# Running total of the propagation layers: engine placement and its semaphores

A Trainium2 kernel in raw Bass, reviewed for correctness before it was run.

## The reference

~~~python
import numpy as np
import jax
import jax.numpy as jnp
def _softmax(x, axis=-1):
    return jax.nn.softmax(x, axis=axis)
def _gelu(x):
    return jax.nn.gelu(x, approximate=True)
def _silu(x):
    return jax.nn.silu(x)
def _sigmoid(x):
    return jax.nn.sigmoid(x)
def _layernorm(x, axis=-1, eps=1e-05):
    m = jnp.mean(x, axis=axis, keepdims=True)
    v = jnp.var(x, axis=axis, keepdims=True)
    return (x - m) / jnp.sqrt(v + eps)
def _scatter_add(tgt, idx, src, axis=0):
    return tgt.at[idx].add(src)
def _segment_sum(src, seg, n):
    return jax.ops.segment_sum(src, seg, n)
kernel_name = 'mk_rec_standalone_d1_rec_r8_f56a24'
def setup_inputs(seed: int=0):
    np.random.seed(seed)
    _w = jnp.asarray
    def _rec_inputs():
        import jax
        import jax.numpy as jnp
        _rk = jax.random.key(seed)
        r_users = jax.random.randint(jax.random.fold_in(_rk, 1), (1024,), 19, 49991, jnp.int32)
        return r_users
    r_users = _rec_inputs()
    def _L0_rec_setup():
        import jax, jax.numpy as jnp
        import numpy as np
        NUM_USERS = 6250
        NUM_ITEMS = 12500
        N_NODES = NUM_USERS + NUM_ITEMS
        NNZ = 250000
        LATENT = 64
        MINI = 16
        N_LAYERS = 3
        BATCH = 1024
        def _propagate(all_emb, rows, cols, vals):
            acc = all_emb
            x = all_emb
            for _ in range(N_LAYERS):
                x = jax.ops.segment_sum(vals[:, None] * x[cols], rows, num_segments=N_NODES)
                acc = acc + x
            return acc / (N_LAYERS + 1)
        def _upsample_nearest(x):
            idx = jnp.arange(LATENT) * MINI // LATENT
            return x[:, idx]
        key = jax.random.key(seed)
        ks = jax.random.split(key, 10)
        return {'emb_user': 0.1 * jax.random.normal(ks[0], (NUM_USERS, LATENT), jnp.float32), 'emb_item': 0.1 * jax.random.normal(ks[1], (NUM_ITEMS, LATENT), jnp.float32), 'bias_user': jnp.zeros((NUM_USERS, 1), jnp.float32), 'bias_item': jnp.zeros((NUM_ITEMS, 1), jnp.float32), 'mm_emb_user': 0.1 * jax.random.normal(ks[2], (NUM_USERS, MINI), jnp.float32), 'mm_emb_item': 0.1 * jax.random.normal(ks[3], (NUM_ITEMS, MINI), jnp.float32), 'graph_vals': jax.random.uniform(ks[4], (NNZ,), jnp.float32) / 32.0, 'users': jax.random.randint(ks[5], (BATCH,), 0, NUM_USERS, jnp.int32), 'graph_rows': jax.random.randint(ks[6], (NNZ,), 0, N_NODES, jnp.int32), 'graph_cols': jax.random.randint(ks[7], (NNZ,), 0, N_NODES, jnp.int32)}
    _L0_rec_all = _L0_rec_setup()
    _L0_rec_in = {k: v for k, v in _L0_rec_all.items() if k in ('emb_user', 'emb_item', 'bias_user', 'bias_item', 'mm_emb_user', 'mm_emb_item', 'graph_vals', 'graph_rows', 'graph_cols')}
    del _L0_rec_all
    return {'r_users': r_users, 'L0_rec_emb_user': _L0_rec_in['emb_user'], 'L0_rec_emb_item': _L0_rec_in['emb_item'], 'L0_rec_bias_user': _L0_rec_in['bias_user'], 'L0_rec_bias_item': _L0_rec_in['bias_item'], 'L0_rec_mm_emb_user': _L0_rec_in['mm_emb_user'], 'L0_rec_mm_emb_item': _L0_rec_in['mm_emb_item'], 'L0_rec_graph_vals': _L0_rec_in['graph_vals'], 'L0_rec_graph_rows': _L0_rec_in['graph_rows'], 'L0_rec_graph_cols': _L0_rec_in['graph_cols']}
def reference(r_users, L0_rec_emb_user, L0_rec_emb_item, L0_rec_bias_user, L0_rec_bias_item, L0_rec_mm_emb_user, L0_rec_mm_emb_item, L0_rec_graph_vals, L0_rec_graph_rows, L0_rec_graph_cols):
    import jax
    import jax.numpy as jnp
    def _L0_rec_ref(emb_user, emb_item, bias_user, bias_item, mm_emb_user, mm_emb_item, graph_vals, users, graph_rows, graph_cols):
        import jax, jax.numpy as jnp
        import numpy as np
        NUM_USERS = 6250
        NUM_ITEMS = 12500
        N_NODES = NUM_USERS + NUM_ITEMS
        NNZ = 250000
        LATENT = 64
        MINI = 16
        N_LAYERS = 3
        BATCH = 1024
        def _propagate(all_emb, rows, cols, vals):
            acc = all_emb
            x = all_emb
            for _ in range(N_LAYERS):
                x = jax.ops.segment_sum(vals[:, None] * x[cols], rows, num_segments=N_NODES)
                acc = acc + x
            return acc / (N_LAYERS + 1)
        def _upsample_nearest(x):
            idx = jnp.arange(LATENT) * MINI // LATENT
            return x[:, idx]
        all_emb = jnp.concatenate([emb_user, emb_item], axis=0)
        light_out = _propagate(all_emb, graph_rows, graph_cols, graph_vals)
        all_users, all_items = (light_out[:NUM_USERS], light_out[NUM_USERS:])
        mm_all = jnp.concatenate([mm_emb_user, mm_emb_item], axis=0)
        mm_out = _propagate(mm_all, graph_rows, graph_cols, graph_vals)
        mm_users, mm_items = (mm_out[:NUM_USERS], mm_out[NUM_USERS:])
        users_emb = all_users[users] + _upsample_nearest(mm_users[users])
        items_emb = all_items + _upsample_nearest(mm_items)
        rating = users_emb @ items_emb.T
        rating = rating + bias_user[users] + bias_item.T
        return jax.nn.sigmoid(rating)
    y = _L0_rec_ref(L0_rec_emb_user, L0_rec_emb_item, L0_rec_bias_user, L0_rec_bias_item, L0_rec_mm_emb_user, L0_rec_mm_emb_item, L0_rec_graph_vals, r_users, L0_rec_graph_rows, L0_rec_graph_cols)
    return y
_drawn_inputs = setup_inputs
def setup_inputs(seed=0):
    import zlib
    import numpy as np
    out = dict(_drawn_inputs(seed))
    spreads = {'L0_rec_bias_user': (0.0, 0.44), 'L0_rec_bias_item': (0.0, 0.1)}
    factors = {'L0_rec_emb_user': 8.0,
     'L0_rec_emb_item': 8.0,
     'L0_rec_mm_emb_user': 8.0,
     'L0_rec_mm_emb_item': 8.0,
     'L0_rec_graph_vals': 8.0}
    for name, (base, spread) in spreads.items():
        noise = np.random.default_rng([zlib.crc32(name.encode()), seed]).standard_normal(out[name].shape)
        drawn = base * np.exp(spread * noise) if base else spread * noise
        out[name] = jnp.asarray(drawn.astype(out[name].dtype))
    for name, factor in factors.items():
        out[name] = (out[name] * factor).astype(out[name].dtype)
    return out
~~~

## The kernel before

This version passed the check below.

Parts that the change does not touch are left out, as marked.

~~~python
import itertools
from contextlib import ExitStack
import concourse.bass as bass
from concourse import mybir
FP32 = mybir.dt.float32
BF16 = mybir.dt.bfloat16
I32 = mybir.dt.int32
U16 = mybir.dt.uint16
U8 = mybir.dt.uint8
ALU = mybir.AluOpType
ACT = mybir.ActivationFunctionType
AX = mybir.AxisListType
P = 128
USERS, ITEMS, F, MINI = 6250, 12500, 64, 16
NODES = USERS + ITEMS
NNZ = 250000
BATCH = 1024
LAYERS = 3
TILES = -(-NODES // P)
LOG_N = 18
WIDE = (1 << LOG_N) // P
LOG_WIDE = LOG_N - 7
T = 1960
LAST_E = NNZ - (P - 1) * T
EVEN_P = (P - 1) // 16 * 16
FILL_ROW = 255 * P
LIFT = 24
SENTINEL = -float(1 << 100)
SUPERS = -(-TILES // 2)
BLOCK = 4
CHUNK = P * BLOCK
RUNS = TILES + 2
PAD = BLOCK - 1
PER_SUPER = PAD * (RUNS - 1) + CHUNK - 1
REAL = -(-(NNZ + SUPERS * PER_SUPER) // CHUNK)
DUMMIES = REAL * CHUNK - NNZ
EXTRA = DUMMIES - SUPERS * PER_SUPER
NEVER = 1.0e6
HALF = 64
ROWS_M = 3 * HALF
MWIDE = 16 * ROWS_M
CHUNKS_M = 4 * ROWS_M
SKIP = CHUNKS_M - REAL
CH0 = SKIP // 4 * 4
CHUNKS = CHUNKS_M - CH0
BODIES = CHUNKS // 16
REST = CHUNKS - BODIES * 16
HALVES = 2 * BODIES + 1
HALF_LOADS = [HALVES, HALVES - 1]
SENT_ROWS = [16 * (8 * BODIES + REST), 16 * 8 * BODIES]
DUOS = CHUNKS // 2
P0 = CH0 // 4
B_FIRST = (2 * HALF * 1024 - DUMMIES) // WIDE
B_EDGE = 2 * HALF * 1024 - DUMMIES - B_FIRST * WIDE
B_LEN = (HALF - B_FIRST) * WIDE
assert CH0 % 4 == 0 and REST == 4 and 0 < B_EDGE < WIDE
OFFSET = (SKIP - CH0) * P
RAISE = 1 << 17
SPARE = CHUNKS * P + 1
MARKS = SUPERS * (RUNS + 1)
MARK_COLS = -(-MARKS // P)
MARK_FIRST, ROW_FIRST, ROW_NEXT, DEST_AT = 10, 114, 119, 124
PIECE_P = [(P0, HALF, HALF + P0), (HALF, 2 * HALF, 0), (2 * HALF, ROWS_M, 2 * HALF)]
UB = 64
MOST_BLOCKS = (NNZ + SUPERS * (PAD * TILES + PAD)) // BLOCK
UNITS = -(-(MOST_BLOCKS + TILES * UB) // UB)
IU = 8
ITERS = -(-UNITS // IU)
ITERS += ITERS % 2
GOTS = 4
LOADS = [-(-(ITERS - g) // GOTS) for g in range(GOTS)]
UNITS = ITERS * IU
assert (ITERS - 2) % GOTS == 0
UCOLS = -(-UNITS // P)
POSTS = UNITS * UB
PARTS = 3
ROW = PARTS * BLOCK * F // 2 + BLOCK // 2
HROW = ROW // 2
assert POSTS % P == 0 and (POSTS // P) % 4 == 0
HG = 14
PAIRS = HG // 2
HIST = T // HG
assert HIST * HG == T and HIST % 2 == 0
VALUES = TILES + 1
PASSES = [(k, [j for j in range(k - 1, -1, -1) if j >= 7] if k > LOG_WIDE else [],
           [j for j in range(k - 1, -1, -1) if j < 7 or k <= LOG_WIDE]) for k in range(1, LOG_N + 1)]
PLACE_ONE = {9: 0, 10: 1, 0: 2, 1: 3, 2: 4, 3: 5, 4: 6, 5: 7, 6: 8, 7: 9, 8: 10}
PLACE_TWO = {16: 0, 17: 1, 11: 2, 12: 3, 13: 4, 14: 5, 15: 6, 9: 7, 10: 8, 7: 9, 8: 10}
STEPS, TURN = [], {}
# ... lines 90 to 95 left out
SORT_STEPS = len(STEPS)
TURNED = [sum(t <= n for t in TURN) for n in range(SORT_STEPS + 1)]
AT = [(n + TURNED[n]) % 2 for n in range(SORT_STEPS + 1)]
OWN_MASK = [t + 1 for t in TURN]
SUBS = [n - sum(m < n for m in OWN_MASK) for n in range(SORT_STEPS + 1)]
WITHIN = {2: 0, 3: 1, 4: 2, 5: 3, 6: 4, 7: 5, 8: 6, 0: 7, 1: 8}
UTILES = -(-USERS // P)
U_LANES = USERS - (UTILES - 1) * P
I_FIRST = UTILES * P - USERS
I_TILES = (NODES // P) - UTILES
I_LAST = NODES - (NODES // P) * P
SIDE = ITEMS // 2
SIDE_TILES = [(USERS + a * SIDE) // P for a in range(2)]
SIDE_LANES = [USERS + a * SIDE - t * P for a, t in enumerate(SIDE_TILES)]
SIDE_TURNS = SIDE_TILES[1] - SIDE_TILES[0] + 1
GROUPS = [(q, min(q + 4, SIDE_TURNS)) for q in range(0, SIDE_TURNS, 4)]
PIECES = [(0, 24), (24, SIDE_TURNS)]
TOT_DONE = 1 + 2 * len(PIECES)
assert SIDE_TILES[1] + SIDE_TURNS == TILES
SPLIT = 21
SPLITS = TILES // SPLIT
assert SPLITS * SPLIT == TILES
XT = PARTS * F
NB = 500
MT = BATCH // P
RATINGS = [(c, min(NB, SIDE - c)) for c in range(0, SIDE, NB)]
def build(nc, users, emb_u, emb_i, bias_u, bias_i, mm_u, mm_i, vals, rows, cols, out):
    lanes_d = nc.dram_tensor("lanes_d", [1, CHUNKS_M * CHUNK], BF16)
    dummies_d = nc.dram_tensor("dummies_d", [1, B_LEN], I32)
    marks_at = nc.dram_tensor("marks_at", [1, MARK_COLS * P], I32)
    marks_value = nc.dram_tensor("marks_value", [1, MARK_COLS * P], FP32)
    places = nc.dram_tensor("places", [SPARE + MARK_COLS * P, 1], FP32)
    lasts_d = nc.dram_tensor("lasts_d", [1, P], FP32)
    carry_d = nc.dram_tensor("carry_d", [1, P], FP32)
    dest_d = nc.dram_tensor("dest_d", [1, CHUNKS * P], I32)
    posts = nc.dram_tensor("posts", [POSTS + CHUNKS * P, ROW], FP32)
    unit_map = nc.dram_tensor("unit_map", [P, UCOLS], I32)
    user_rows = nc.dram_tensor("user_rows", [P * UTILES, F], FP32)
    out_v = out.rearrange("(p m) (a n) -> p m a n", m=MT, a=2)
    posts_flat = posts.rearrange("r w -> (r w)")
    with ExitStack() as ctx:
        def sb(name, shape, dt):
            return ctx.enter_context(nc.sbuf_tensor(name, shape, dt))
        def sem(name):
            return ctx.enter_context(nc.semaphore(name))
# ... lines 141 to 169 left out
        W = RUNS + 1
# ... lines 171 to 259 left out
        psum = ctx.enter_context(nc.psum_tensor("psum", [P, 8, 512], FP32))
# ... lines 261 to 396 left out
        MSTEPS_HIGH = [16, 15, 14, 13, 12, 11, 10, 9]
        MSTEPS_LOW = [8, 7, 6, 5, 4, 3, 2, 1, 0]
        TURNS = 2 * (LOG_N - LOG_WIDE)
        KEY_SORTED = SORT_STEPS + 4 * TURNS
        KEY_M1 = KEY_SORTED + 6
        KEY_HIGH = KEY_M1 + 2 + len(MSTEPS_HIGH)
        KEY_M2 = KEY_HIGH + 6
        KEY_LOW = KEY_M2 + len(MSTEPS_LOW)
        KEY_M3 = KEY_LOW + 6
        LOAD_HIGH = SORT_STEPS + 2 + len(MSTEPS_HIGH)
        LOAD_LOW = LOAD_HIGH + len(MSTEPS_LOW)
# ... lines 408 to 413 left out
        AT_SORTED = AT[SORT_STEPS]
        SUBS_SORTED = SUBS[SORT_STEPS] - SORT_STEPS - 2
        MASKS_SORTED = SUBS[SORT_STEPS]
        AT_M1 = 1 - AT_SORTED
        AT_HIGH = (AT_M1 + 1 + len(MSTEPS_HIGH)) % 2
        AT_M2 = 1 - AT_HIGH
        AT_LOW = (AT_M2 + len(MSTEPS_LOW)) % 2
        AT_M3 = 1 - AT_LOW
        MERGES = [(SORT_STEPS + 2 + q, j, 2, KEY_M1 + 2 + q, (AT_M1 + 1 + q) % 2) for q, j in enumerate(MSTEPS_HIGH)]
        MERGES += [(LOAD_HIGH + q, j, 1, KEY_M2 + q, (AT_M2 + q) % 2) for q, j in enumerate(MSTEPS_LOW)]
        AHEADS = SORT_STEPS + 1 + len(MSTEPS_HIGH) + len(MSTEPS_LOW)
        block = ctx.enter_context(nc.Block())
        @block.sync
        def _(sp):
# ... lines 428 to 487 left out
            for a, b, s in ((0, HALF, HALF), (HALF, 2 * HALF, 0)):
                sp.dma_start(by_row[a:b, :], lanes_b[s:s + HALF, 0:WIDE]).then_inc(s_lanesd, 16)
            for h in range(2):
                sp.dma_start(by_row[P:ROWS_M, h * 1024:(h + 1) * 1024], lanes_b[h * HALF:(h + 1) * HALF, WIDE:MWIDE]).then_inc(s_lanesd, 16)
            sp.wait_ge(s_lanesd, 64)
            sp.wait_ge(s_decoded, 1)
            for layer in range(LAYERS):
                done = layer * CHUNKS
                if layer:
                    sp.wait_ge(s_unit, layer * ITERS + GOTS)
                def lanes(i, h, n):
                    for b in range(n // 4):
# ... lines 500 to 532 left out
        def _(act):
# ... lines 534 to 538 left out
            def ahead(n):
                if n:
                    act.wait_ge(s_load, n)
                else:
                    act.wait_ge(s_vals, 48)
                    act.wait_ge(s_blank, 4)
# ... lines 545 to 562 left out
            for n in range(SORT_STEPS):
# ... lines 564 to 567 left out
                ahead(n)
                if n + 1 < SORT_STEPS and n + 1 not in OWN_MASK:
                    mask_of(n + 1)
            act.wait_ge(s_load, SORT_STEPS)
# ... lines 572 to 601 left out
            for b in range(6):
                act.wait_ge(s_turned, TN_M3 + 6 + b + 1)
                nc.scalar.activation(loads[AT_M3][:, b * 512:(b + 1) * 512], psum[:, 6 + b % 2, :], ACT.Copy).then_inc(s_lturn, 1)
            act.wait_ge(s_decoded, 1)
            act.wait_ge(s_x0, 1)
            act.wait_ge(s_zeroed, 64)
            def cast_one(layer, q):
                a, b = q * SPLIT, (q + 1) * SPLIT
                nc.scalar.activation(xparts[:, a:b, 0, :], new3[:, a:b, :], ACT.Copy).then_inc(s_x1, 1)
            def cast_two(layer, q):
                a, b = q * SPLIT, (q + 1) * SPLIT
                act.wait_ge(s_xr, layer * SPLITS + q + 1)
                nc.scalar.activation(xparts[:, a:b, 1, :], rest[q % 2], ACT.Copy).then_inc(s_x2, 1)
            for layer in range(LAYERS):
                done = layer * CHUNKS
                if layer:
                    act.wait_ge(s_add, layer * ITERS + 2)
                cast_one(layer, 0)
                for q in range(SPLITS):
                    if q + 1 < SPLITS:
                        cast_one(layer, q + 1)
                    cast_two(layer, q)
                def refill(i, h, first, n):
                    if layer or not first:
                        act.wait_ge(s_scat[h], i * 128 + layer * SENT_ROWS[h])
                    at = bass.ds(i * 16 + h * 8, n)
                    nc.scalar.activation(dring[:, h, 0:n], dest_m[:, at], ACT.Copy)
                    nc.scalar.activation(msg_lanes[:, h * 16:h * 16 + 2 * n, :], lanes_m[:, at, :].rearrange("p s (a e) -> p (s a) e", e=2), ACT.Copy)
                def take_apart(i, first, pairs=8):
                    for d in range(pairs):
                        s = d % 2
                        if d % 4 == 0:
                            refill(i, d // 4, first, min(8, 2 * pairs - 2 * d))
                        act.wait_ge(s_scaled, i * 8 + (layer * DUOS + d + 5))
                        nc.scalar.activation(msg_parts[:, 0, 4 * d:4 * d + 4, :], scaled_high[s], ACT.Copy).then_inc(s_high, 1)
                        for k, scale in enumerate((2.0 ** -15, 2.0 ** -23)):
                            last = nc.scalar.activation(digits[s][:, k, :], scaled_byte[s][k], ACT.Copy, scale=scale)
                        last.then_inc(s_digits, 1)
                act.wait_ge(s_x3, (layer + 1) * SPLITS)
                take_apart(0, True)
                with act.Fori(1, BODIES) as i:
                    take_apart(i, False)
                take_apart(BODIES, False, REST // 2)
                def copy_lanes(i, g):
                    act.wait_ge(s_got[g], i * 16 + (layer * LOADS[g] + 1) * 16)
                    nc.scalar.activation(lanes_c[g], lanes_t[g], ACT.Copy).then_inc(s_laned, 1)
                with act.Fori(0, ITERS // GOTS) as i:
                    for g in range(GOTS):
                        copy_lanes(i, g)
                for g in range(ITERS % GOTS):
                    copy_lanes(ITERS // GOTS, g)
            for g in range(len(GROUPS)):
                act.wait_ge(s_turns, g + 1)
# ... lines 655 to 659 left out
            for j, (c, w) in enumerate(RATINGS):
                for m in range(MT):
                    act.wait_ge(s_biased, j * MT + m + 1)
                    nc.scalar.activation(rated[:, m, :, 0:w], rated[:, m, :, 0:w], ACT.Sigmoid,
                                         bias=who_bias[:, m:m + 1]).then_inc(s_sig, 1)
        @block.gpsimd
        def _(pool):
            pool.iota(iota_i[:, :], pattern=[[1, RUNS]], base=0, channel_multiplier=0).then_inc(s_const, 1)
            pool.iota(lane_i[:, :], pattern=[[1, 1]], base=0, channel_multiplier=1).then_inc(s_const, 1)
            pool.iota(unit_no[:, :], pattern=[[1, UCOLS]], base=0, channel_multiplier=UCOLS).then_inc(s_const, 1)
            pool.iota(nom_i[:, 0:RUNS], pattern=[[PAD, RUNS]], base=0, channel_multiplier=PER_SUPER).then_inc(s_const, 1)
            pool.iota(nom_i[:, RUNS:RUNS + 1], pattern=[[1, 1]], base=PER_SUPER, channel_multiplier=PER_SUPER).then_inc(s_const, 1)
            pool.iota(each_i, pattern=[[1, PER_SUPER]], base=0, channel_multiplier=PER_SUPER).then_inc(s_const, 1)
            pool.iota(run_i.rearrange("p (r e) -> p r e", e=PAD), pattern=[[1, RUNS - 1], [0, PAD]], base=256 * (1 + LIFT),
                      channel_multiplier=256).then_inc(s_const, 1)
            pool.memset(edge_f, SENTINEL).then_inc(s_const, 1)
            pool.memset(blank, 0.0).then_inc(s_const, 1)
            def greater_of(n):
                k, j, way = STEPS[n]
                low, high = pair(keys[AT[n]], j, way)
                if n:
                    pool.wait_ge(s_key, n + 4 * TURNED[n])
                if j == k - 1 and k <= LOG_WIDE:
                    pool.wait_ge(s_flipped, k)
                if SUBS[n] >= 2:
                    pool.wait_ge(s_mask, SUBS[n] - 1)
                nc.gpsimd.tensor_tensor(greater[SUBS[n] % 2].rearrange("p (a c) -> p a c", c=low[0].shape[2]), low[0], high[0],
                                        ALU.subtract).then_inc(s_greater, 1)
            for n in range(SORT_STEPS):
                if n not in OWN_MASK:
                    greater_of(n)
                if n == MARK_FIRST - 1:
                    pool.iota(order_i, pattern=[[1, CHUNKS]], base=-OFFSET - RAISE, channel_multiplier=CHUNKS).then_inc(s_orders, 1)
                    pool.wait_ge(s_noplaces, 16)
                    pool.wait_ge(s_tabin, 32)
                k = n - MARK_FIRST
                if 0 <= k < MARK_COLS:
                    pool.indirect_dma_start(
                        out=places[:, :], out_offset=bass.IndirectOffsetOnAxis(ap=spot_i[:, k:k + 1], axis=0),
                        in_=spot_v[:, k:k + 1], in_offset=None).then_inc(s_placed, 16)
            for n, j, way, keyed, at in MERGES:
                low, high = merged(keys[at], j, way)
                pool.wait_ge(s_key, keyed)
                pool.wait_ge(s_mask, n - 2 - SORT_STEPS + MASKS_SORTED + 1)
                done = 0
                for a, b in zip(low, high):
                    size = a.shape[1] * a.shape[2]
                    last = nc.gpsimd.tensor_tensor(greater_m[n % 2][:, done:done + size].rearrange("p (a c) -> p a c", c=a.shape[2]), a, b, ALU.subtract)
                    done += size
                last.then_inc(s_greater, 1)
            pool.wait_ge(s_zeroed, 64)
            for layer in range(LAYERS):
                done = layer * CHUNKS
                def scatter(i, chunks):
                    for n in range(chunks):
                        h, c = n // 8, n % 8
                        if n % 2 == 0:
                            pool.wait_ge(s_msg, i * 8 + (layer * DUOS + n // 2 + 1))
                        pool.sem_inc(s_pace, 1)
                        pool.indirect_dma_start(
                            out=posts[:, :], out_offset=bass.IndirectOffsetOnAxis(ap=dring[:, h, c:c + 1], axis=0),
                            in_=msg[:, n, :], in_offset=None).then_inc(s_scat[h], 16)
                with pool.Fori(0, BODIES) as i:
                    scatter(i, 16)
                scatter(BODIES, REST)
                pool.wait_ge(s_taken, (layer + 1) * SPLITS)
                pool.memset(new[:, :], 0.0).then_inc(s_clean, 1)
            pool.wait_ge(s_whoidx, 1)
            for m in range(MT):
                pool.indirect_dma_start(
                    out=who_bias[:, m:m + 1], out_offset=None, in_=bias_u[:, :],
                    in_offset=bass.IndirectOffsetOnAxis(ap=who_i[:, 0, m:m + 1], axis=0)).then_inc(s_whobias, 16)
            pool.wait_ge(s_urows, 16)
            for m in range(MT):
                pool.indirect_dma_start(
                    out=who_emb[:, m, :], out_offset=None, in_=user_rows[:, :],
                    in_offset=bass.IndirectOffsetOnAxis(ap=who_i[:, 3, m:m + 1], axis=0)).then_inc(s_uemb, 16)
        @block.vector
        def _(dve):
            chain = [0]
            def link(ins):
                chain[0] += 1
                ins.then_inc(s_dve, 1)
                dve.wait_ge(s_dve, chain[0])
            nc.vector.memset(rows_i[96:P, LAST_E:T], FILL_ROW).then_inc(s_blank, 1)
            nc.vector.memset(cols_i[96:P, LAST_E:T], 0).then_inc(s_blank, 1)
            nc.vector.memset(loads[0][:, T:WIDE], 0.0)
            nc.vector.memset(loads[0][96:P, LAST_E:T], 0.0).then_inc(s_blank, 1)
            nc.vector.memset(new3[:, TILES - 1, :], 0.0)
            nc.vector.memset(mini[:, TILES - 1, :], 0.0).then_inc(s_blank, 1)
            nc.vector.memset(zeros[:, :], 0.0)
            nc.vector.memset(nothing[:, :], 0.0)
            nc.vector.memset(xparts[:, TILES, :, :], 0.0)
# ... lines 753 to 778 left out
            for b in range(7):
                of = turn[:, b:b + 1] if b < 6 else back[:, 1:2]
                last = nc.vector.tensor_scalar(diagonals[:, b * P:(b + 1) * P], ident[:, :], of, None, ALU.mult)
            last.then_inc(s_diagonals, 1)
# ... lines 783 to 787 left out
            link(nc.vector.tensor_copy(col_b, bits_b))
            def hot_group(i, s, first):
                if not first:
                    dve.wait_ge(s_hotused, i * 2 + (s - 1))
                of = [b[:, bass.ds(i * (2 * HG) + s * HG, HG)].rearrange("p (g o c) -> p g o c", o=1, c=2) for b in (col_b, row_b)]
# ... lines 793 to 820 left out
            small = mini.rearrange("p t (f o) -> p (t f) o", o=1)
            nc.vector.tensor_tensor(new4, new4, small.broadcast_to([P, TILES * MINI, F // MINI]), ALU.add).then_inc(s_x0, 1)
            dve.wait_ge(s_hotused, HIST)
            link(nc.vector.memset(incl, 0.0))
# ... lines 825 to 852 left out
            nc.vector.tensor_scalar(key_n, key_n, 15, None, ALU.logical_shift_left).then_inc(s_dkeys, 1)
            dve.wait_ge(s_x0, 1)
            nc.vector.memset(b_raw, SENTINEL).then_inc(s_dkeys, 1)
            dve.wait_ge(s_perrow, 1)
# ... lines 857 to 896 left out
            def flips(k, n):
# ... lines 898 to 903 left out
                elif k < LOG_WIDE:
# ... lines 905 to 907 left out
                    last = nc.vector.tensor_scalar(v[:, :, 1, :, 0, :], v[:, :, 1, :, 0, :], -1.0, None, ALU.mult)
                else:
                    one, two = (v[0] for v in pair(of, LOG_WIDE - 1, 1))
                    nc.vector.tensor_scalar(one, one, turn[:, 7:8], None, ALU.mult)
# ... lines 912 to 943 left out
            def order_keys(n):
# ... lines 945 to 947 left out
                if n:
                    dve.wait_ge(s_key, n + 4 * TURNED[n])
                    dve.wait_ge(s_greater, SUBS[n])
                if j == k - 1 and k <= LOG_WIDE:
                    dve.wait_ge(s_flipped, k)
                if n in OWN_MASK:
# ... lines 954 to 956 left out
            def move_values(n):
                k, j, way = STEPS[n]
                if n in OWN_MASK:
                    dve.wait_ge(s_ownmask, OWN_MASK.index(n) + 1)
                else:
                    dve.wait_ge(s_mask, SUBS[n] + 1)
                c = pair(keys[0], j, way)[0][0].shape[2]
# ... lines 964 to 969 left out
                if c > 512:
                    of, to = (v[:, 0, :, :].rearrange("p w (x c) -> p w x c", c=256) for v in (of, to))
                    m = m.rearrange("p o (x c) -> p o x c", c=256).broadcast_to([P, 2, c // 256, 256])
                else:
                    m = m.rearrange("p a (o c) -> p a o c", o=1).broadcast_to([P, WIDE // 2 // c, 2, c])
                nc.vector.copy_predicated(to, m, of).then_inc(s_load, 1)
            def bring(n):
                dve.wait_ge(s_greater, SUBS[n])
                for b in range(4) if TURN[n] == "out" else range(2, 4):
                    dve.wait_ge(s_turned, 8 * (TURNED[n] - 1) + b + 1)
                    to = keys[AT[n]][:, b * 512:(b + 1) * 512]
                    if TURN[n] == "out":
                        t = STEPS[n][0] - LOG_WIDE - 1
                        by_q = "p (q i) -> p q i"
                        nc.vector.tensor_tensor(to.rearrange(by_q, q=4), psum[:, 4 + b, :].rearrange(by_q, q=4),
                                                signs[:, t * P:(t + 1) * P].rearrange("p (o i) -> p o i", o=1).broadcast_to([P, 4, P]),
                                                ALU.mult).then_inc(s_key, 1)
                    else:
                        nc.vector.tensor_copy(bank_of(keys[AT[n]], b), bank_turned(b, "in")).then_inc(s_key, 1)
            def fill_rows():
# ... lines 990 to 1005 left out
            for n in range(SORT_STEPS):
# ... lines 1007 to 1016 left out
                order_keys(n)
                if j == 0 and k < LOG_WIDE:
                    flips(k + 1, n + 1)
                if n and n not in TURN:
                    move_values(n - 1)
            move_values(SORT_STEPS - 1)
# ... lines 1023 to 1029 left out
            for b in range(6):
                dve.wait_ge(s_turned, TN_M1 + b + 1)
                of, to = psum[:, 6 + b % 2, :], keys[AT_M1][:, b * 512:(b + 1) * 512]
                if b < 4:
                    of, to = bank_natural(of), to.rearrange("p (q z m) -> p q z m", q=4, z=4)
                nc.vector.tensor_scalar(to, of, -1.0 if b < 4 else 1.0, None, ALU.mult).then_inc(s_key, 1)
            a, b = AT_M1, 1 - AT_M1
            n = SORT_STEPS
# ... lines 1038 to 1094 left out
                nc.vector.tensor_copy(flat_v[:, to].rearrange(of_rows, o=2, k=8), by_row(loads[AT_M3], p))
                nc.vector.tensor_copy(flat_l[:, to].rearrange(of_rows, o=2, k=8), by_row(bits_m, p))
                to = slice((p - P0) * 4, (e - P0) * 4)
                firsts = slice(0, 8, 4)
                last = nc.vector.tensor_copy(super_f[:, to].rearrange(of_rows, o=2, k=2), by_row(other_i, p)[0:1, :, :, firsts])
            link(last)
            link(nc.vector.tensor_scalar(super_f, super_f, 1.0 + LIFT, 0.0, ALU.subtract, ALU.max))
            link(nc.vector.tensor_scalar(super_f, super_f, float(SUPERS - 1), None, ALU.min))
            nc.vector.tensor_scalar(super_d[:, :], super_f, float(2 * PARTS), None, ALU.mult)
            nc.vector.memset(xparts[:, TILES, :, :], 0.0).then_inc(s_decoded, 1)
            dve.wait_ge(s_uoff, 16)
            dve.sem_inc(s_hots, 4)
            dve.sem_inc(s_sent, 2)
            dve.sem_inc(s_scaled, 4)
            dve.sem_inc(s_unit, GOTS)
            dve.sem_inc(s_add, 2)
            offs = unit_off[:, :].rearrange("o (i u) -> o i u", u=IU)
            nc.vector.tensor_copy(first_off[:, :].rearrange("o (i u) -> o i u", u=1), offs[:, :, 0:1])
            nc.vector.tensor_tensor(slot_off[:, :].rearrange("o (i u) -> o i u", u=IU), offs,
                                    offs[:, :, 0:1].broadcast_to([1, P * UCOLS // IU, IU]), ALU.subtract).then_inc(s_slots, 1)
            dve.wait_ge(s_slots, 1)
            def keep_rest(layer, q):
                a, b = q * SPLIT, (q + 1) * SPLIT
                dve.wait_ge(s_x1, layer * SPLITS + q + 1)
                if q >= 2:
                    dve.wait_ge(s_x3, layer * SPLITS + q - 1)
                nc.vector.tensor_tensor(rest[q % 2], new3[:, a:b, :], xparts[:, a:b, 0, :], ALU.subtract).then_inc(s_xr, 1)
            def take(layer, q):
                a, b = q * SPLIT, (q + 1) * SPLIT
                if layer == 0:
                    nc.vector.tensor_copy(total3[:, a:b, :], new3[:, a:b, :]).then_inc(s_taken, 1)
                else:
                    nc.vector.tensor_tensor(total3[:, a:b, :], total3[:, a:b, :], new3[:, a:b, :], ALU.add).then_inc(s_taken, 1)
            def third_part(layer, q):
                a, b = q * SPLIT, (q + 1) * SPLIT
                dve.wait_ge(s_x2, layer * SPLITS + q + 1)
                dve.wait_ge(s_xr, layer * SPLITS + q + 1)
                nc.vector.tensor_tensor(xparts[:, a:b, 2, :], rest[q % 2], xparts[:, a:b, 1, :], ALU.subtract).then_inc(s_x3, 1)
            for layer in range(LAYERS):
                done = layer * CHUNKS
                dve.wait_ge(s_lanesd, 64)
                dve.wait_ge(s_dest, 64)
                keep_rest(layer, 0)
                for q in range(SPLITS):
                    if q + 1 < SPLITS:
                        keep_rest(layer, q + 1)
                    third_part(layer, q)
                dve.wait_ge(s_x3, (layer + 1) * SPLITS)
                def scale(i, d, at):
                    by_edge = "p (e f) -> p e f"
                    nc.vector.tensor_tensor(scaled[d % 2].rearrange(by_edge, f=F), psum[:, d % 4, :].rearrange(by_edge, f=F),
                                            vals_m[:, bass.ds(i * 16 + 2 * at, 2), :].rearrange("p c b -> p (c b)").rearrange("p (e o) -> p e o", o=1).broadcast_to([P, 8, F]),
                                            ALU.mult).then_inc(s_scaled, 1)
                def low_parts(i, d, at):
                    g = layer * DUOS + at + 1
                    s, q = d % 2, slice(4 * d, 4 * d + 4)
                    dve.wait_ge(s_high, i * 8 + g)
                    nc.vector.tensor_scalar(power[s].bitcast(U16).rearrange("p (q w) -> p q w", q=4), msg_parts[:, 0, q, :].bitcast(U16), 0xFF80, None,
                                            ALU.bitwise_and).then_inc(s_power, 1)
                    dve.wait_ge(s_power, i * 8 + g)
                    dve.wait_ge(s_digits, i * 8 + g)
                    nc.vector.tensor_tensor(msg_parts[:, 1:PARTS, q, :], digits[s].rearrange("p k (q w) -> p k q w", q=4),
                                            power[s].rearrange("p (o q w) -> p o q w", o=1, q=4).broadcast_to([P, 2, 4, 2 * F]),
                                            ALU.mult).then_inc(s_msg, 1)
                def send(i, first, pairs=8):
                    for d in range(pairs):
                        h, j = d // 4, d % 4
                        dve.wait_ge(s_sent, i * 8 + (layer * DUOS + d + 1))
                        if not (first and d < 2):
                            if first and d == 2:
                                dve.wait_ge(s_taken, layer * SPLITS + 2)
                            scale(i, (d + 6) % 8, d - 2)
                        if j % 2 == 0:
                            dve.wait_ge(s_idx[j // 2], i * 32 + (layer * HALF_LOADS[j // 2] + h + 1) * 16)
                        for k in range(2):
                            last = nc.vector.tensor_scalar(hot[d % 2][:, k, :], idx[j // 2][:, j % 2 * 2 * CHUNK:(j % 2 + 1) * 2 * CHUNK],
                                                           lane_f[:, k:k + 1], None, ALU.is_equal)
                        last.then_inc(s_hots, 1)
                        if not (first and d < 3):
                            low_parts(i, (d + 5) % 8, d - 3)
                        if first and d < SPLITS:
                            take(layer, d)
                send(0, True)
                with dve.Fori(1, BODIES) as i:
                    send(i, False)
                send(BODIES, False, pairs=REST // 2)
                low_parts(BODIES, 7, -1)
                for d in range(2):
                    dve.wait_ge(s_sent, (layer + 1) * DUOS + d + 1)
                    scale(BODIES, d, d)
                for d in range(2):
                    low_parts(BODIES, d, d)
                def prepare(i, s, at_g):
                    it = layer * ITERS + s
                    dve.wait_ge(s_laned, i * 2 + (it + 1))
                    for q in range(2):
                        nc.vector.tensor_tensor(spread[s % 2][:, 4 * q:4 * q + 4, :, :],
                                                lanes_c[at_g][:, 4 * q:4 * q + 4, :].rearrange("p u (o e) -> p u o e", o=1).broadcast_to([P, 4, P, 2]),
                                                wide_lane[:, :, :].rearrange("p (o l) e -> p o l e", o=1).broadcast_to([P, 4, P, 2]),
                                                ALU.is_equal).then_inc(s_spread, 1)
                def add(i, s, at_t):
                    it = layer * ITERS + s
                    dve.wait_ge(s_unit, i * 2 + (it + GOTS + 1))
                    dve.wait_ge(s_add, i * 2 + (it + 2))
                    tiles = new[:, bass.ds(at_t, IU * F)]
                    nc.vector.tensor_tensor(tiles, tiles, psum[:, s % 2, :], ALU.add).then_inc(s_add, 1)
                def tiles_at(first, n):
                    return nc.values_load_multi_w_load_instructions(
                        first_off[0:1, bass.ds(first, n)], engines=(mybir.EngineType.DVE,), min_val=0,
                        max_val=(TILES - 1) * F, skip_runtime_bounds_check_because="the chip clamps each to (TILES - 1) * F above")[1]
                prepare(0, 0, 0)
                prepare(0, 1, 1)
                dve.wait_ge(s_clean, layer + 1)
                add(0, 0, tiles_at(0, 1)[0])
                with dve.Fori(0, (ITERS - 2) // GOTS) as i:
                    at_t = tiles_at(i * GOTS + 1, GOTS)
                    for g in range(GOTS):
                        prepare(i * 2, 2 + g, (2 + g) % GOTS)
                        add(i * 2, 1 + g, at_t[g])
                add(ITERS // 2, -1, tiles_at(ITERS - 1, 1)[0])
            dve.wait_ge(s_add, LAYERS * ITERS + 2)
            nc.vector.tensor_tensor(user_sums, total[:, 0:UTILES * F], new[:, 0:UTILES * F], ALU.add).then_inc(s_tot, 1)
            for p, e in PIECES:
                for a in range(2):
                    tiles = slice(SIDE_TILES[a] + p, SIDE_TILES[a] + e)
                    nc.vector.tensor_tensor(sides[:, p:e, a, :], total3[:, tiles, :], new3[:, tiles, :], ALU.add).then_inc(s_tot, 1)
            for g in range(len(GROUPS)):
                dve.wait_ge(s_turns, g + 1)
# ... lines 1223 to 1238 left out
        def _(pe):
# ... lines 1240 to 1280 left out
            def room(b, key_from, keyed, load_from):
                if b >= 2:
                    if b - 2 < keyed:
                        pe.wait_ge(s_key, key_from + b - 1)
                    else:
                        pe.wait_ge(s_lturn, load_from + b - 2 - keyed + 1)
            def flat_turn(of, b, q):
# ... lines 1288 to 1293 left out
            for b in range(10):
# ... lines 1295 to 1298 left out
                for q in range(4):
                    if b < 4:
                        of = sorted_turn(keys[AT_SORTED], b, q)
                    elif b < 6:
                        of = flat_turn(b_keys, b - 4, q)
                    else:
                        of = sorted_turn(loads[AT_SORTED], b - 6, q)
                    last = pe.transpose(psum[:, 6 + b % 2, q * P:(q + 1) * P], of, ident[:, :])
                last.then_inc(s_turned, 1)
            pe.wait_ge(s_key, KEY_HIGH)
            for b in range(12):
# ... lines 1310 to 1312 left out
                for q in range(4):
                    last = pe.transpose(psum[:, 6 + b % 2, q * P:(q + 1) * P],
                                        flat_turn((keys if b < 6 else loads)[AT_HIGH], b % 6, q), ident[:, :])
                last.then_inc(s_turned, 1)
            pe.wait_ge(s_key, KEY_LOW)
            for b in range(12):
# ... lines 1319 to 1321 left out
                for q in range(4):
                    last = pe.transpose(psum[:, 6 + b % 2, q * P:(q + 1) * P],
                                        flat_turn((keys if b < 6 else loads)[AT_LOW], b % 6, q), ident[:, :])
                last.then_inc(s_turned, 1)
            for layer in range(LAYERS):
                done = layer * CHUNKS
                if layer:
                    pe.wait_ge(s_add, layer * ITERS + 2)
                else:
                    pe.wait_ge(s_lturn, LT_M3)
                    pe.wait_ge(s_decoded, 1)
                def supers(i, n):
                    return nc.values_load_multi_w_load_instructions(
                        super_d[0:1, bass.ds(i * 16 + n, 4)], engines=(mybir.EngineType.PE,), min_val=0,
                        max_val=(SUPERS - 1) * 2 * PARTS, skip_runtime_bounds_check_because="the chip clamps each above")[1]
                def sums(i, chunks=16):
                    for n in range(chunks):
# ... lines 1339 to 1344 left out
                        for b in range(BLOCK):
                            for k in range(2):
                                of = hot[d % 2][:, k, n % 2 * CHUNK + b * P:n % 2 * CHUNK + (b + 1) * P]
                                for x in range(PARTS):
                                    last = pe.matmul(psum[:, d % 4, (n % 2 * BLOCK + b) * F:(n % 2 * BLOCK + b + 1) * F], of,
                                                     xflat[:, bass.ds(at_d[c] * F + (k * XT + x * F), F)],
                                                     start=(k == 0 and x == 0), stop=(k == 1 and x == PARTS - 1), skip_group_check=True)
                        if n % 2 == 1:
                            last.then_inc(s_sent, 1)
# ... lines 1354 to 1357 left out
                def add_up(i, g):
                    s, it = g % 2, layer * ITERS + g
                    _, at_u = nc.values_load_multi_w_load_instructions(
                        slot_off[0:1, bass.ds(i * (GOTS * IU) + g * IU, IU)], engines=(mybir.EngineType.PE,), min_val=0,
                        max_val=(IU - 1) * F, skip_runtime_bounds_check_because="each tile has a unit, so that IU units in a row meet at most IU tiles")
                    pe.wait_ge(s_add, i * GOTS + (it + 1))
                    pe.matmul(psum[:, s, :], nothing[:, 0:P], nothing[:, :], start=True, stop=True, skip_group_check=True)
                    for u in range(IU):
# ... lines 1366 to 1377 left out
            for g, (first, end) in enumerate(GROUPS):
                pe.wait_ge(s_tot, 3 if end <= PIECES[0][1] else TOT_DONE)
                if g >= 4:
                    for a in range(2):
# ... lines 1382 to 1404 left out
_INS = ["r_users", "L0_rec_emb_user", "L0_rec_emb_item", "L0_rec_bias_user", "L0_rec_bias_item",
        "L0_rec_mm_emb_user", "L0_rec_mm_emb_item", "L0_rec_graph_vals", "L0_rec_graph_rows",
        "L0_rec_graph_cols"]
def kernel(**inputs):
# ... lines 1409 to 1414 left out
    for name in _INS:
# ... lines 1416 to 1419 left out
        args.append(nc.dram_tensor(name, a.shape, _mybir.dt.from_np(a.dtype), kind="ExternalInput").ap())
    args.append(nc.dram_tensor("out", (BATCH, ITEMS), _mybir.dt.float32, kind="ExternalOutput").ap())
# ... lines 1422 to 1425 left out
~~~

## The change

Each layer adds the current embeddings `new3` into `total3` before `new` is cleared for the next sums. The seven slices of that work leave the Vector queue, where they were interleaved with the first turns of `send`, and go to the head of each layer on GpSimd, which is otherwise idle until the first message is ready. GpSimd waits for the previous layer's last add, or in layer 0 for the decoded and stored sort results and the initial embeddings. Since GpSimd also clears `new`, the wait on `s_taken` before the clear is dropped.

~~~diff
--- before.py
+++ after.py
@@ -709,8 +709,20 @@
                 last.then_inc(s_greater, 1)
             pool.wait_ge(s_zeroed, 64)
             for layer in range(LAYERS):
                 done = layer * CHUNKS
+                if layer:
+                    pool.wait_ge(s_add, layer * ITERS + 2)
+                else:
+                    pool.wait_ge(s_lanesd, 64)
+                    pool.wait_ge(s_decoded, 1)
+                    pool.wait_ge(s_x0, 1)
+                for q in range(SPLITS):
+                    a, b = q * SPLIT, (q + 1) * SPLIT
+                    if layer == 0:
+                        nc.gpsimd.tensor_copy(total3[:, a:b, :], new3[:, a:b, :]).then_inc(s_taken, 1)
+                    else:
+                        nc.gpsimd.tensor_tensor(total3[:, a:b, :], total3[:, a:b, :], new3[:, a:b, :], ALU.add).then_inc(s_taken, 1)
                 def scatter(i, chunks):
                     for n in range(chunks):
                         h, c = n // 8, n % 8
                         if n % 2 == 0:
@@ -721,9 +733,8 @@
                             in_=msg[:, n, :], in_offset=None).then_inc(s_scat[h], 16)
                 with pool.Fori(0, BODIES) as i:
                     scatter(i, 16)
                 scatter(BODIES, REST)
-                pool.wait_ge(s_taken, (layer + 1) * SPLITS)
                 pool.memset(new[:, :], 0.0).then_inc(s_clean, 1)
             pool.wait_ge(s_whoidx, 1)
             for m in range(MT):
                 pool.indirect_dma_start(
@@ -1118,14 +1129,8 @@
                 dve.wait_ge(s_x1, layer * SPLITS + q + 1)
                 if q >= 2:
                     dve.wait_ge(s_x3, layer * SPLITS + q - 1)
                 nc.vector.tensor_tensor(rest[q % 2], new3[:, a:b, :], xparts[:, a:b, 0, :], ALU.subtract).then_inc(s_xr, 1)
-            def take(layer, q):
-                a, b = q * SPLIT, (q + 1) * SPLIT
-                if layer == 0:
-                    nc.vector.tensor_copy(total3[:, a:b, :], new3[:, a:b, :]).then_inc(s_taken, 1)
-                else:
-                    nc.vector.tensor_tensor(total3[:, a:b, :], total3[:, a:b, :], new3[:, a:b, :], ALU.add).then_inc(s_taken, 1)
             def third_part(layer, q):
                 a, b = q * SPLIT, (q + 1) * SPLIT
                 dve.wait_ge(s_x2, layer * SPLITS + q + 1)
                 dve.wait_ge(s_xr, layer * SPLITS + q + 1)
@@ -1171,10 +1176,8 @@
                                                            lane_f[:, k:k + 1], None, ALU.is_equal)
                         last.then_inc(s_hots, 1)
                         if not (first and d < 3):
                             low_parts(i, (d + 5) % 8, d - 3)
-                        if first and d < SPLITS:
-                            take(layer, d)
                 send(0, True)
                 with dve.Fori(1, BODIES) as i:
                     send(i, False)
                 send(BODIES, False, pairs=REST // 2)
~~~

## The check

The check is the build for the chip, then a run in the instruction-level simulator with its race detector on. The run must end, and the outputs must be finite and agree with the reference within bounds. The ways it can end:

A. it passes
B. a data race: two accesses to the same memory (SBUF, PSUM or DRAM) that nothing orders, a PSUM bank conflict among them
C. a semaphore race: a wait that different increments can meet, or an increment or clear that is not ordered with a wait and can change what the wait sees
D. deadlock or hang: instructions wait on each other for ever, whether the build finds the cycle, the simulator stops, or the run times out
E. NaN or inf turns up in an output or on the way
F. wrong values: finite, but they differ from the reference by more than the check allows
G. a read of memory that was never written or still holds another tile's data, or an access out of bounds
H. the build refuses the kernel: no space, an operand or instruction that the hardware rules do not allow, or a check of the builder such as low-precision accumulation
I. the chip stops the program with an error

## The review, before the run

**Counts.** TILES = 147, SPLIT = 21 and SPLITS = 7. CHUNKS = 628, BODIES = 39, REST = 4 and DUOS = 314. `s_taken` is now raised only by GpSimd, 7 per layer, 21 in all. Its one remaining wait is Vector's `dve.wait_ge(s_taken, layer * SPLITS + 2)` at `d == 2`, for 2, 9 and 16. All three are reached, and there is a single incrementing engine.

**Start of layers 1 and 2.** `pool.wait_ge(s_add, layer * ITERS + 2)` matches the priming `dve.sem_inc(s_add, 2)` plus ITERS adds per layer. Every add into `new` has landed before GpSimd reads it. Those adds follow `dve.wait_ge(s_clean, layer + 1)`, so the chain take, memset, `s_clean`, adds, `s_add` also orders the previous layer's write of `total3` before this layer's read. Safe.

**Start of layer 0.** `s_x0` covers the finished `new`. `s_decoded` comes after Vector's decode of the sort buffers. `s_lanesd` reaches 64 from four DMAs, so the stores from `lanes_b` are done. Vector also waited on `s_dest` and `s_uoff` before its old takes, and GpSimd does not. That matters only if `total` shares bytes with a buffer those DMAs or the following offset copies use. `s_dest` is otherwise explained by `dest_m`, which ACT reads after `s_x3`. The allocations are not shown, so some risk stays.

**Deadlock.** The takes need only earlier-layer adds or pre-layer work, and none of that needs this layer's scatters. Vector at `d == 2` waits for two takes that need nothing from `send`. No cycle.

**Other users of `new`.** ACT `cast_one` and Vector `keep_rest` only read it alongside the takes. The wait at `d == 2` suggests that `scaled`, and perhaps `digits` and `power`, reuse the first 42 tiles of `new`. If so, it now orders GpSimd takes 0 and 1 before the first `scale`, and ACT and `low_parts` follow through `s_scaled`. The memset follows the last `s_msg` wait, so those scratch uses and all casts are finished.

**Final read of `total`.** Vector reads it for `user_sums` and `sides` after `s_clean` reached 3. The layer-2 memset completes after the takes queued before it on GpSimd. The merge stage already relies on that, signalling only `last.then_inc(s_greater, 1)` for several GpSimd instructions.

**Least trusted place.** `pool.wait_ge(s_taken, (layer + 1) * SPLITS)` before `pool.memset(new[:, :], 0.0)` is gone. Takes 2 to 6 read tiles that the memset overwrites. The only semaphore path back to GpSimd, `s_taken` +2 to Vector to `s_msg`, proves takes 0 and 1 complete.

The rest is a write after a read on one queue, with 628 scatters between. The two instructions use the same partitions, so each GpSimd core handles its own bytes in order. The Trainium skill's GPSIMD Engine Reference warns only about reading partitions that a different core wrote in the preceding instruction. On the chip this is therefore sound.

The detector could be stricter. Vector carries explicit waits for the same kind of hazard, such as `dve.wait_ge(s_x3, layer * SPLITS + q - 1)` before `rest` is rewritten. That author also writes waits that are implied anyway, such as `s_xr` in `third_part`, so this is not proof that the detector demands them. Keeping the deleted line would have cost nothing.

**Operands and numerics.** These are SBUF fp32 copy and add instructions, legal on GpSimd with no PSUM operand. Slices, order of sums and dtype are unchanged. `total3` is first written by a full copy of all 147 tiles, so there is no unwritten read. Local names `a`, `b` and `q` collide with nothing used later in the GpSimd program.

Chances: A 51, B 41, C 1, D 2, E 1, F 1, G 1, H 1, I 1.

Forecast: A.

## The result

The version failed with a data race.

~~~text
RaceCondition: Single-core race (core 0)
WRITE(new) without proper synchronization with prior op READ(new) which is Pool instruction #280, but this WRITE is only synchronized with Pool instructions through #279.
Prior Instruction I-3456 :  PL TensorCopy out=[dt.float32@total_set+2688:[[9408, 128], [1, 1344]]] in=[dt.float32@new_set+2688:[[9856, 128], [1, 1344]]]  update:S[s_taken]++1
Current Instruction I-3576 :  PL Memset out=[dt.float32@new_set:[[9856, 128], [1, 9856]]] mode=Const constant=0  update:S[s_clean]++1
~~~

## The repair

A later version passed the same check. Against the failing version:

~~~diff
--- before.py
+++ after.py
@@ -728,18 +728,19 @@
                         if n % 2 == 0:
                             pool.wait_ge(s_msg, i * 8 + (layer * DUOS + n // 2 + 1))
                         pool.sem_inc(s_pace, 1)
                         pool.indirect_dma_start(
                             out=posts[:, :], out_offset=bass.IndirectOffsetOnAxis(ap=dring[:, h, c:c + 1], axis=0),
                             in_=msg[:, n, :], in_offset=None).then_inc(s_scat[h], 16)
                 with pool.Fori(0, BODIES) as i:
                     scatter(i, 16)
                 scatter(BODIES, REST)
+                pool.wait_ge(s_taken, (layer + 1) * SPLITS)
                 pool.memset(new[:, :], 0.0).then_inc(s_clean, 1)
             pool.wait_ge(s_whoidx, 1)
             for m in range(MT):
                 pool.indirect_dma_start(
                     out=who_bias[:, m:m + 1], out_offset=None, in_=bias_u[:, :],
                     in_offset=bass.IndirectOffsetOnAxis(ap=who_i[:, 0, m:m + 1], axis=0)).then_inc(s_whobias, 16)
             pool.wait_ge(s_urows, 16)
             for m in range(MT):
                 pool.indirect_dma_start(
~~~

## Why

The fault is the removal of `pool.wait_ge(s_taken, (layer + 1) * SPLITS)` from in front of `pool.memset(new[:, :], 0.0).then_inc(s_clean, 1)`. In the old version that wait held GpSimd until Vector's seven takes had read `new`. In the failing version GpSimd does the takes itself, and the wait was dropped as if the queue's order were enough. The race detector does not accept queue order for this pair: a take reads `new`, and a later instruction of the same engine overwrites it.

The message identifies the take. The prior instruction is a `TensorCopy`, which a take is only when `layer == 0`. One slice is SPLIT × F = 21 × 64 = 1344 elements, and the offset in `new_set+2688` is 2 × 1344. So Pool instruction #280 is the take with q = 2. The memset covers all of `new`, so it overwrites that slice.

The phrase "only synchronized with Pool instructions through #279" also follows from the code. The takes are issued in order, so #279 is read here as the take with q = 1. In the shown code GpSimd learns, before the memset of the same layer, that its own takes have finished by one path only:

1. Takes 0 and 1 raise `s_taken` to 2.
2. In `send(0, True)`, at `d == 2`, Vector runs `dve.wait_ge(s_taken, layer * SPLITS + 2)`, a wait for 2 in layer 0.
3. The first `low_parts` of the layer comes at `d == 3`, after that wait, and it raises `s_msg`.
4. GpSimd's `scatter` waits on `s_msg`, so those waits prove that takes 0 and 1 are complete.

No shown line raises the count that GpSimd has observed beyond 2 before the memset. Takes 2 to 6 were therefore unproved, and the report names the first of them. The 628 scatters between (39 × 16 + 4) add no wait on `s_taken`. By the same code layers 1 and 2 have the same gap at counts 9 and 16. The tool printed only the layer 0 pair.

The repair is one line, the deleted wait put back in the same place. `s_taken` rises by 7 per layer and only the takes raise it. Reaching 7, 14 and 21 therefore means every take of that layer, and of the layers before it, has completed. The memset is then ordered after all seven reads. There is no deadlock: the takes stand at the head of the layer in GpSimd's own code, before the scatters and before the wait, and none of them depends on the memset of the same layer. The repaired version passed, so the rest of the move needed no change: the new waits at the layer head and the takes on GpSimd stand.

The wait supplies the missing order rather than hiding the pair from the checker. The evidence does not show whether the memset ever reached a slice before its take had finished reading. The tool reports missing order and says nothing of wrong values.

## On a chip

Harm on a chip is unlikely but was not run. The GPSIMD Engine Reference of the Trainium skill says that core k serves partitions 16k to 16k+15 of every instruction and starts the next one when its share of the last is done, and the takes and the memset both span all 128 partitions, so each core would read its own bytes before clearing them. The page does not state a guarantee for a write after a read on one queue, so this remains an inference.

## The review in hindsight

The review found the exact place. It named the deleted wait as the least trusted, and it worked out that the only path back "proves takes 0 and 1 complete" while takes 2 to 6 stay open. That is the boundary the tool reported. It gave B 41 and still forecast A.

The review did add that "The detector could be stricter"; the step that went wrong is letting "On the chip this is therefore sound" weigh more in the forecast for a check that runs a race detector. What GpSimd's cores do with their own partitions does not settle what the detector counts as ordered.

The second weak step set aside Vector's `dve.wait_ge(s_x3, layer * SPLITS + q - 1)` by likening it to the `s_xr` wait in `third_part`. The two are not alike. The `s_xr` wait is implied, since ACT waits for the same count before raising `s_x2`. The `s_x3` wait is implied by nothing in the shown casts: the one wait inside them is on `s_xr`, and `s_x3` is raised by Vector itself. It is a same-engine wait for a write after a read, in a kernel that had passed, and it matched what the deleted line would have become once the takes ran on GpSimd. `link` makes Vector wait on its own `s_dve` too.

The merge stage was a fair precedent for `total` after `s_clean`. It shows that a signal on a later instruction covers earlier ones, and gives no ground for issuing an overwrite without a wait.

## What to carry to other kernels

When work moves onto the engine that later overwrites its input, do not drop the wait that used to cross engines: in this run the race detector refused a write after a read on one GpSimd queue that no semaphore ordered. Trace which count the overwriting engine has really observed; a wait by another engine for 2 of 7 increments proves two of the seven instructions and no more of them. Judge a check by what it enforces, and treat a same-engine wait that no other path implies, in code that passed, as a sign that it is needed.
